# A change to a kernel

A Trainium2 kernel in raw Bass. Each change is traced through the code before it is run; then its result is given, and at the end why.

## The kernel

This version passes the check below. Parts that the changes do not touch are left out, as marked.

~~~python
import numpy as np
import concourse.bass as bass
from concourse import mybir
from contextlib import ExitStack
def attention_and_mixture(nc, x, wa, wp, ba, bv, bp, tab, wqk, wgv, wo, ident_in, mask_in, out):
    F32, F32R, BF = mybir.dt.float32, mybir.dt.float32r, mybir.dt.bfloat16
    ALU, ACT, AX = mybir.AluOpType, mybir.ActivationFunctionType, mybir.AxisListType
    B, T, C = x.shape
    P = 128
    NT = T // P
    ROUNDS = wa.shape[0]
    UNITS = ROUNDS * B
    LAST = UNITS + 3
    EPS = 1e-5
    HA, DA = 16, C // 16
    GA = 4
    SA = HA // GA
    SCALE_A = float(1.0 / np.sqrt(np.float32(DA)))
    SPLITS_Q = (0, 1, 0, 1, 2, 0)
    SPLITS_K = (0, 0, 1, 1, 0, 2)
    NSP = len(SPLITS_Q)
    ROWS_P1 = 96
    ROWS_P2 = ROWS_P1 + 2
    HF, DF, E = 8, 64, wo.shape[0] // 64
# ... lines 25 to 27 left out
    PAIRS = HF // 2
    NG = 2 * HF * E
    NX = E * DF
    ZCH = [(0, 128), (128, 256), (256, NX)]
# ... lines 32 to 43 left out
    with ctx:
# ... lines 45 to 48 left out
        class Signal:
            def __init__(self, name, per, unit=1, times=UNITS):
                self.sem = ctx.enter_context(nc.semaphore(name))
                self.per, self.unit, self.times = per, unit, times
                self.first = per * unit
            def at(self, j, n, lag=0):
                value = j * self.first + ((1 - lag) * self.per + n) * self.unit
                return min(max(value, 0), (self.times + 1) * self.first)
# ... lines 57 to 65 left out
        xl = sb("xl", [P, NT, C])
        xr = sb("xr", [P, NT, C])
        xn = sb("xn", [P, NT, C])
        xnT = sb("xnT", [C, T])
# ... lines 70 to 74 left out
        parts = sb("parts", [P, 2, 3, T], BF)
        Qs = sb("Qs", [ROWS_P2, HA, T], BF)
        Ks = sb("Ks", [ROWS_P2, HA, T], BF)
        Vs = sb("Vs", [P, NT, HA, DA + 1])
# ... lines 79 to 87 left out
        wqk_s = sb("wqk_s", [P, 2 * HF * DF])
        wgv_s = sb("wgv_s", [P, NG + NX])
        wo_s = sb("wo_s", [P, 3, C])
        Qf = sb("Qf", [P, PAIRS, T])
        Kf = sb("Kf", [P, PAIRS, T])
        Pq = sb("Pq", [P, 2, GF * NT, T])
        gate = sb("gate", [P, E, NT, 2 * HF])
        xv = sb("xv", [P, NT, NX])
# ... lines 96 to 112 left out
        ZT = parts[:, :, :, :].rearrange("p q c t -> p (q c t)").bitcast(F32).rearrange("p (c t) -> p c t", c=3)
        S1 = [pb("S1a"), pb("S1b"), pb("S1c")]
# ... lines 115 to 117 left out
        M0_USES = ["rows1",
                   "rows2", "ZT1", "F out",
                   "rows3", "A xnT", "A qp",
                   "A kp",
                   "A yNT", "F xnT", "F gate1", "F gate3", "F k0", "F k1",
                   "rows0", "F k2", "F k3"]
        M1_USES = ["YT6",
# ... lines 125 to 129 left out
                   "YT4", "F gate0", "F gate2", "F q0", "F q1",
                   "YT5", "F q2", "F q3"]
        N_BANKS = [NA_B] * SA + [NF_B] * SF
        NS = SA + SF
        STEPS = NA_B
        F_STEPS = [(6, 8), (6, 9), (7, 6), (7, 8)]
        V_STEPS = [(s, b) for s, bs in ((1, (8, 9)), (2, (1, 3, 5, 8)), (3, (0, 2, 4, 7)), (4, (0, 1, 3, 4, 5, 6, 7)),
                                        (5, (0, 1, 2)))
                   for b in bs]
        N1 = sum(N_BANKS)
        AHEAD = 2
        BEFORE2 = [sum(N_BANKS[:s]) for s in range(NS)]
        BEFORE1 = [sum(N_BANKS[i % NS] for i in range(AHEAD, AHEAD + s)) for s in range(NS)]
        m0_filled = Signal("m0_filled", len(M0_USES), times=LAST)
        m0_drained = Signal("m0_drained", len(M0_USES), times=LAST)
        m1_filled = Signal("m1_filled", len(M1_USES), times=LAST)
        m1_drained = Signal("m1_drained", len(M1_USES), times=LAST)
        s1_filled = Signal("s1_filled", N1, times=LAST)
        s1_read = Signal("s1_read", SA * NA_B, times=LAST)
        s2_filled = Signal("s2_filled", N1, times=LAST)
# ... lines 150 to 160 stand in the diff
        resA_stored = Signal("resA_stored", 1, 16)
        resF_stored = Signal("resF_stored", 1, 16)
        wa_loaded = Signal("wa_loaded", 4, 16)
        scattered = Signal("scattered", 2 * NSP, 16)
        rowsA_in = Signal("rowsA_in", 2 * SA, 16)
        maxF_ready = Signal("maxF_ready", SF * NF_B)
        expF_done = Signal("expF_done", SF * NF_B)
        resA_ready = Signal("resA_ready", 1)
        resF_ready = Signal("resF_ready", 1)
        varA_ready = Signal("varA_ready", 1)
        varF_ready = Signal("varF_ready", 1)
        rstdA_ready = Signal("rstdA_ready", 1)
        rstdF_ready = Signal("rstdF_ready", 1)
        xnA_ready = Signal("xnA_ready", 1)
        xnF_ready = Signal("xnF_ready", 1)
        rot_ready = Signal("rot_ready", 2)
        part0_ready = Signal("part0_ready", 2)
        rest1_ready = Signal("rest1_ready", 2)
        part1_ready = Signal("part1_ready", 2)
        part2_ready = Signal("part2_ready", 2)
# ... lines 181 to 200 left out
        def place(k, use):
            uses = M0_USES if use in M0_USES else M1_USES
            if k == UNITS + 1:
                late = [u for u in uses if u in ("ZT0", "ZT1", "ZT2", "F out")]
# ... lines 205 to 215 left out
            signal = m0_drained if use in M0_USES else m1_drained
            return signal.sem, signal.at(k, place(k, use))
        def steps_of_output(k):
            return ((3, 9), (4, 1)) if k == UNITS + 1 else ((1, 9), (2, 1))
        def s1_free(k, n):
            if n <= 0:
                return (s1_read.sem, s1_read.at(k, n, 0))
            slot = max(i for i in range(NS) if BEFORE1[i] < n)
            group, b = (slot + AHEAD) % NS, n - BEFORE1[slot]
            if group >= SA:
                return expF_done.sem, expF_done.at(k, (group - SA) * NF_B + b, 2)
            done = sum(N_BANKS[(i + AHEAD) % NS] for i in range(slot) if (i + AHEAD) % NS < SA) + b
            return s1_read.sem, s1_read.at(k, done)
        def parts_of(j):
            return dict(a=0 <= j - 1 < UNITS, f=0 <= j - 2 < UNITS, f_end=0 <= j - 3 < UNITS, a_prep=0 <= j < UNITS,
                        f_prep=0 <= j - 1 < UNITS)
        block = ctx.enter_context(nc.Block())
        @block.sync
        def _(sp):
# ... lines 235 to 252 stand in the diff
                    for i in range(2):
                        sp.dma_start(Qs[ROWS_P1 + i:ROWS_P1 + i + 1, GA * group:GA * group + GA, :],
                                     mrowA[i * GA * NT:(i + 1) * GA * NT, :]).then_inc(rowsA_in.sem, 16)
                if f_end:
                    sp.wait_ge(resA_ready.sem, resA_ready.at(j, 1, 2))
                    sp.dma_start(xr[:, :, :], stream(j - 3)).then_inc(xrF_loaded.sem, 16)
                if a:
                    rows(1)
# ... lines 261 to 271 stand in the diff
                    sp.wait_ge(resF_ready.sem, resF_ready.at(j, 1, 3))
                    sp.dma_start(stream(j - 3), res[:, :, :]).then_inc(resF_stored.sem, 16)
# ... lines 274 to 286 stand in the diff
                                         parts[:, qk, order[r], :]).then_inc(scattered.sem, 16)
                if a:
                    sp.wait_ge(resA_ready.sem, resA_ready.at(j, 1, 1))
                    sp.dma_start(stream(j - 1), res[:, :, :]).then_inc(resA_stored.sem, 16)
                if a_prep:
                    rows(0)
            for j in range(LAST):
                iteration(j, **parts_of(j))
            sp.wait_ge(resF_stored.sem, resF_stored.at(UNITS - 1, 1))
        @block.tensor
        def _(pe):
            for s in (m0_filled, m1_filled, s1_filled, s2_filled, y_filled):
                pe.sem_inc(s.sem, s.first)
            pe.wait_ge(consts_loaded.sem, 16 * NSET)
            pe.wait_ge(dve_init.sem, dve_init.per)
            pe.wait_ge(consts_cast.sem, consts_cast.per)
            def iteration(j, a, f, f_end, a_prep, f_prep):
                def skip(use):
                    pe.wait_ge(*free_for(j, use))
                    pe.sem_inc(is_full(use), 1)
                    pe.sem_inc(is_free(use), 1)
                def pass1(slot, b):
                    group, n = (slot + AHEAD) % NS, BEFORE1[slot] + b + 1
                    t = S1[(n - 1) % len(S1)]
                    if group >= SA and b % GF:
                        return
                    if not (a if slot < 2 else f if slot < 6 else a_prep):
                        if b == 0:
                            pe.wait_ge(*s1_free(j, n - 1))
                            pe.sem_inc(s1_filled.sem, N_BANKS[group])
                            if group < SA:
                                pe.sem_inc(s1_read.sem, N_BANKS[group])
                        return
                    if group == 0 and b == 0:
                        pe.wait_ge(scattered.sem, scattered.at(j, 2 * NSP))
# ... lines 322 to 328 stand in the diff
                            nc.tensor.matmul(t[:, col:col + keys], Qs[0:ROWS_P1, hh, qt * P:keys],
                                             Ks[0:ROWS_P1, hh, 0:keys], start=True, stop=False)
                            last = nc.tensor.matmul(t[:, col + qt * P:col + keys], identb[:, :], maskb[:, :],
                                                    start=False, stop=True)
                        last.then_inc(s1_filled.sem, 1)
                    else:
# ... lines 335 to 340 stand in the diff
                    n = BEFORE2[slot] + b + 1
                    t = S2[(n - 1) % len(S2)]
                    if not (a if slot < SA else f):
                        if b == 0:
                            pe.wait_ge(exps_done.sem, exps_done.at(j, n - 1))
# ... lines 346 to 351 stand in the diff
                    if slot < SA:
                        for h, kt, col in BANKS_A2[b]:
                            hh = GA * slot + h
                            last = nc.tensor.matmul(t[:, col:col + T - kt * P], Ks[0:ROWS_P2, hh, kt * P:kt * P + P],
                                                    Qs[0:ROWS_P2, hh, kt * P:T], start=True, stop=True)
                    else:
                        pe.wait_ge(expF_done.sem, expF_done.at(j, NF_B * (slot - SA) + b + 1, 2))
                        for kt in range(NT):
                            last = nc.tensor.transpose(t[:, kt * P:kt * P + P], Pq[:, slot % 2, b, kt * P:kt * P + P],
                                                       ident[:, :])
                    last.then_inc(s2_filled.sem, 1)
                def has_values(slot):
                    return f_end if slot == 0 else a if slot <= SA else f
                def values(slot, kt):
                    group = (slot - 1) % NS
                    if not has_values(slot):
                        if kt == 0:
                            pe.wait_ge(y_copied.sem, y_copied.at(j, slot))
                            pe.sem_inc(y_filled.sem, 1)
# ... lines 371 to 374 left out
                    if group < SA:
# ... lines 376 to 380 left out
                        for h in range(GA):
                            b, col = next((b, c) for b in range(NA_B) for hh, t, c in BANKS_A2[b] if (hh, t) == (h, kt))
                            last = nc.tensor.matmul(Y[32 * h:32 * h + DA + 1, kt * P:T], Vs[:, kt, GA * group + h, :],
                                                    PT[:, group % 2, b, col:col + T - kt * P],
                                                    start=(kt == 0), stop=(kt == NT - 1), tile_position=(0, 32 * h))
                    else:
                        if kt == 0:
                            pe.wait_ge(exps_done.sem, exps_done.at(j, BEFORE2[slot]))
# ... lines 389 to 396 left out
                def rows(group):
                    use = f"rows{group}"
                    if not (a_prep if group == 0 else a):
# ... lines 400 to 406 left out
                def value_transposes(slot):
                    use = f"YT{(slot - 2) % NS}"
                    if not (f_end if slot < 2 else a if slot < 2 + SA else f):
                        return skip(use)
                    pe.wait_ge(y_copied.sem, y_copied.at(j, slot))
                    pe.wait_ge(*free_for(j, use))
                    t = bank(use)
                    for i in range(NT):
                        last = nc.tensor.transpose(t[:, i * P:(i + 1) * P], ySB[:, i * P:(i + 1) * P], ident[:, :])
                    last.then_inc(is_full(use), 1)
                def xn_transposes(use, has):
                    if not has:
                        return skip(use)
                    if use == "A xnT":
                        pe.wait_ge(xnA_ready.sem, xnA_ready.at(j, 1))
                    else:
                        pe.wait_ge(xnF_ready.sem, xnF_ready.at(j, 1, 1))
                    pe.wait_ge(*free_for(j, use))
                    t = bank(use)
                    for i in range(NT):
                        last = nc.tensor.transpose(t[:, i * P:(i + 1) * P], xn[:, i, :], ident[:, :])
                    last.then_inc(is_full(use), 1)
                def a_project(use):
                    if not a_prep:
                        return skip(use)
                    if use == "A q":
                        pe.wait_ge(wa_loaded.sem, wa_loaded.at(j, 4))
                        pe.wait_ge(*drained(j, "A xnT"))
# ... lines 435 to 437 left out
                    nc.tensor.matmul(t[:, :], wa_s[:, w, :], xnT[:, :], start=True, stop=True).then_inc(is_full(use), 1)
                def a_project_values():
                    if not a_prep:
# ... lines 441 to 443 left out
                    for i in range(NT):
                        last = nc.tensor.matmul(t[:, i * C:(i + 1) * C], xnT[:, i * P:(i + 1) * P], wa_s[:, 4, :],
# ... lines 446 to 456 left out
                def a_output():
                    if not a:
                        return skip("A out")
                    pe.wait_ge(xrA_loaded.sem, xrA_loaded.at(j, 3, 1))
                    pe.wait_ge(*drained(j, "A yNT"))
                    pe.wait_ge(*free_for(j, "A out"))
                    t = bank("A out")
                    for i in range(NT):
                        last = nc.tensor.matmul(t[:, i * C:(i + 1) * C], yT[:, i * P:(i + 1) * P], wp_s[:, :],
                                                start=True, stop=True)
                    last.then_inc(is_full("A out"), 1)
                def f_project(p):
                    for i, use in enumerate((f"F q{p}", f"F k{p}")):
                        if not f_prep:
                            skip(use)
                            continue
                        pe.wait_ge(*free_for(j, use))
                        t = bank(use)
                        w0 = i * HF * DF + p * P
                        nc.tensor.matmul(t[:, :], wqk_s[:, w0:w0 + P], xnT[:, :], start=True,
                                         stop=True).then_inc(is_full(use), 1)
                def f_gates(i):
                    use = f"F gate{i}"
                    if not f_prep:
# ... lines 481 to 486 stand in the diff
                                     start=True, stop=True).then_inc(is_full(use), 1)
                def z_transposes(c):
                    use = f"ZT{c}"
                    if not f_end:
                        return skip(use)
                    if c == 0:
                        pe.wait_ge(z_acc.sem, z_acc.at(j, HF - 1, 3))
                    lo, hi = ZCH[c]
                    pe.wait_ge(*free_for(j, use))
                    t = bank(use)
                    for i in range(NT):
                        zi = Z[:, i, :, :].rearrange("p e d -> p (e d)")
                        last = nc.tensor.transpose(t[0:hi - lo, i * P:(i + 1) * P], zi[:, lo:hi], ident[:, :])
                    last.then_inc(is_full(use), 1)
                def f_output():
                    if not f_end:
                        return skip("F out")
                    pe.wait_ge(*drained(j, "ZT2"))
                    pe.wait_ge(*drained(j, "ZT1"))
                    pe.wait_ge(*free_for(j, "F out"))
                    t = bank("F out")
                    for i in range(NT):
                        for c, (lo, hi) in enumerate(ZCH):
                            last = nc.tensor.matmul(t[:, i * C:(i + 1) * C], ZT[0:hi - lo, c, i * P:(i + 1) * P],
                                                    wo_s[0:hi - lo, c, :], start=(c == 0), stop=(c == 2))
# ... lines 512 to 517 stand in the diff
                        if b < N_BANKS[slot]:
                            pass2(slot, b)
# ... lines 520 to 526 stand in the diff
                        if at == (2, 6):
                            a_project("A q")
                        if at == (2, 7):
                            a_project("A qp")
                        if at == (3, 4):
                            a_project("A k")
                            a_project("A kp")
                        if at == (5, 3):
                            a_project_values()
                        if at == (5, 2):
# ... lines 537 to 553 stand in the diff
                            z_transposes(1)
                            z_transposes(2)
                        if at == out_step:
                            f_output()
            for j in range(LAST):
                iteration(j, **parts_of(j))
        @block.scalar
        def _(act):
            for s in (exps_done, expF_done, y_copied, part0_ready, part1_ready, sig_e):
                act.sem_inc(s.sem, s.first)
            act.wait_ge(consts_loaded.sem, 16 * NSET)
            nc.scalar.activation(identb[:, :], ident[:, :], ACT.Copy).then_inc(consts_cast.sem, 1)
            nc.scalar.activation(maskb[:, :], maskf, ACT.Copy).then_inc(consts_cast.sem, 1)
            def iteration(j, a, f, f_end, a_prep, f_prep):
                def drain(use, dst, src):
                    act.wait_ge(*filled(j, use))
                    nc.scalar.activation(dst, src, ACT.Copy).then_inc(is_free(use), 1)
                def exps(slot, b):
                    n = BEFORE2[slot] + b + 1
                    if b == 0:
                        act.wait_ge(y_filled.sem, y_filled.at(j, slot))
                    act.wait_ge(s2_filled.sem, s2_filled.at(j, n))
# ... lines 576 to 584 left out
                def exps_f(slot, b):
# ... lines 586 to 590 left out
                    nc.scalar.activation(Pq[:, g % 2, b, :], S1[(n - 1) % len(S1)][:, :], ACT.Exp,
                                         bias=nmaxF[:, GF * g + h, qt:qt + 1],
                                         accum_out=denF[:, qt, GF * g + h:GF * g + h + 1]).then_inc(expF_done.sem, 1)
                def rows(group):
                    if not (a_prep if group == 0 else a):
                        return
                    act.wait_ge(rowsA_in.sem, rowsA_in.at(j, 2 * group, 1 if group else 0))
                    drain(f"rows{group}", mrowA[:, :], bank(f"rows{group}")[:, :].bitcast(BF)[0:2 * GA * NT, 0:P])
                def part0(qk):
                    act.wait_ge(rot_ready.sem, rot_ready.at(j, qk + 1))
                    if qk == 0:
                        act.wait_ge(scattered.sem, scattered.at(j, 0))
                    nc.scalar.activation(parts[:, qk, 0, :], rot, ACT.Copy).then_inc(part0_ready.sem, 1)
                def part1(qk):
                    act.wait_ge(rest1_ready.sem, rest1_ready.at(j, qk + 1))
                    nc.scalar.activation(parts[:, qk, 1, :], rot2, ACT.Copy).then_inc(part1_ready.sem, 1)
                def f_copies(p):
                    act.wait_ge(expF_done.sem, expF_done.at(j, NF_B * (p + 1), 2))
                    act.wait_ge(*filled(j, f"F q{p}"))
                    nc.scalar.activation(Qf[:, p, :], bank(f"F q{p}")[:, :], ACT.Copy,
                                         scale=SCALE_F).then_inc(is_free(f"F q{p}"), 1)
                    drain(f"F k{p}", Kf[:, p, :], bank(f"F k{p}")[:, :])
                def f_gates(i):
                    use = f"F gate{i}"
                    if i == 0:
                        act.wait_ge(v_mult.sem, v_mult.at(j, v_mult.per, 2))
                    act.wait_ge(*filled(j, use))
                    nc.scalar.activation(gate[:, :, i, :], bank(use)[:, 0:NG].rearrange("p (e g) -> p e g", e=E), ACT.Copy)
                    nc.scalar.activation(xv[:, i, :], bank(use)[:, NG:NG + NX], ACT.Copy).then_inc(is_free(use), 1)
                z_step, out_step = steps_of_output(j)
                for slot in range(NS):
                    for b in range(STEPS):
                        if 2 <= slot < 6 and 1 <= b <= NF_B and f:
                            exps_f(slot, b - 1)
                        if b < N_BANKS[slot] and (a if slot < SA else f):
                            exps(slot, b)
                        at = (slot, b)
                        if b == 8 and (f_end if slot == 0 else a if slot <= SA else f):
                            act.wait_ge(y_filled.sem, y_filled.at(j, slot + 1))
                            nc.scalar.activation(ySB[:, :], Y[:, :], ACT.Copy).then_inc(y_copied.sem, 1)
                        if at == (5, 2) and a:
                            drain("A yNT", yT[:, :], bank("A yNT")[:, :])
                        if b == 3 and (slot + 1) % NS < SA:
                            rows((slot + 1) % NS)
                        if at == (2, 5) and a_prep:
                            act.wait_ge(*filled(j, "A v", 1))
                            act.wait_ge(*filled(j, "F k3", 1))
                            drain("A xnT", xnT[:, :], bank("A xnT")[:, :])
                        if at in ((2, 9), (3, 9)) and a_prep:
# ... lines 640 to 645 stand in the diff
                        if at in F_STEPS and f_prep:
                            f_copies(F_STEPS.index(at))
                        if at == (6, 5) and f_prep:
                            f_gates(0)
                            f_gates(1)
                        if at == (6, 6) and f_prep:
                            f_gates(2)
                            f_gates(3)
                        if at == z_step and f_end:
                            for c in range(3):
                                lo, hi = ZCH[c]
                                if c == 0:
                                    act.wait_ge(scattered.sem, scattered.at(j, 0))
                                drain(f"ZT{c}", ZT[0:hi - lo, c, :], bank(f"ZT{c}")[0:hi - lo, :])
                        if at == (6, 7) and f_prep:
                            act.wait_ge(*drained(j, "F gate2"))
                            act.wait_ge(*drained(j, "F gate3"))
                            nc.scalar.activation(wv_s[:, :, :, :].rearrange("p e t h -> p (e t) h"),
                                                 gate[:, :, :, 0:HF].rearrange("p e t h -> p (e t) h"),
                                                 ACT.Exp, scale=-1.0).then_inc(sig_e.sem, 1)
            for j in range(LAST):
                iteration(j, **parts_of(j))
        @block.vector
        def _(dve):
            for s in (m0_drained, m1_drained, s1_read, maxF_ready, resA_ready, resF_ready, varA_ready, varF_ready, xnA_ready,
# ... lines 671 to 683 stand in the diff
                    for i in range(NT):
                        last = nc.vector.bn_stats(stats[:, i, :], src[:, i, :])
                    last.then_inc(chain.sem, 1)
                    dve.wait_ge(chain.sem, chain.at(j, 1, lag))
                    for i in range(NT):
                        last = nc.vector.bn_aggr(mv[:, i, :], stats[:, i, :])
                    last.then_inc(chain.sem, 1)
                    dve.wait_ge(chain.sem, chain.at(j, 2, lag))
                    nc.vector.tensor_scalar(var_eps[:, :], mv[:, :, 1], EPS, None, ALU.add).then_inc(var_ready.sem, 1)
                def normalise(src, rstd_ready, xn_ready, lag):
                    dve.wait_ge(rstd_ready.sem, rstd_ready.at(j, 1, lag))
                    for i in range(NT):
                        last = nc.vector.tensor_scalar(xn[:, i, :], src[:, i, :], mv[:, i, 0:1], rstd[:, i:i + 1],
                                                       ALU.subtract, ALU.mult)
                    last.then_inc(xn_ready.sem, 1)
                def rotate(qk, half):
                    use = (("A q", "A qp"), ("A k", "A kp"))[qk][half]
                    if qk == 0 and half == 0:
                        dve.wait_ge(wa_loaded.sem, wa_loaded.at(j, 4))
                    if qk and half == 0:
                        dve.wait_ge(part2_ready.sem, part2_ready.at(j, 1))
                    dve.wait_ge(*filled(j, use))
                    nc.vector.scalar_tensor_tensor((rot, rot2)[half], bank(use)[:, :],
                                                   ba_s[:, 2 * qk + half:2 * qk + half + 1], tab_s[:, half, :],
                                                   ALU.add, ALU.mult).then_inc(is_free(use), 1)
                    if half:
                        for use in (("A q", "A qp"), ("A k", "A kp"))[qk]:
                            dve.wait_ge(*drained(j, use))
                        nc.vector.tensor_tensor(rot, rot, rot2, ALU.add).then_inc(rot_ready.sem, 1)
                def a_values():
                    dve.wait_ge(y_filled.sem, y_filled.at(j, SA + 1))
                    dve.wait_ge(*filled(j, "A v"))
                    nc.vector.tensor_tensor(
                        Vs[:, :, :, 0:DA], bank("A v")[:, :].rearrange("p (t h d) -> p t h d", t=NT, h=HA),
                        bv_s[:, :].rearrange("p (h d) -> p h d", h=HA).unsqueeze(1).broadcast_to([P, NT, HA, DA]),
                        ALU.add).then_inc(is_free("A v"), 1)
                def maxima(slot, b):
                    group, n = (slot + AHEAD) % NS, BEFORE1[slot] + b + 1
                    dve.wait_ge(s1_filled.sem, s1_filled.at(j, n))
                    t = S1[(n - 1) % len(S1)]
# ... lines 724 to 739 left out
                def split_maxima(group, lag):
# ... lines 741 to 746 left out
                    dve.wait_ge(*filled(j, f"rows{before}", 1 if group == 1 else 0))
# ... lines 748 to 751 left out
                def a_norm(g):
                    dve.wait_ge(*filled(j, f"YT{g}"))
                    v = bank(f"YT{g}")[:, :].rearrange("p (t h r) -> p t h r", t=NT, h=GA)
                    nc.vector.reciprocal(recA[:, :, :], v[:, :, :, DA]).then_inc(normA_chain.sem, 1)
                    dve.wait_ge(normA_chain.sem, normA_chain.at(j, g + 1, 1))
                    nc.vector.tensor_tensor(
                        yN[:, :, GA * DA * g:GA * DA * (g + 1)].rearrange("p t (h d) -> p t h d", h=GA), v[:, :, :, 0:DA],
                        recA[:, :, :].unsqueeze(3).broadcast_to([P, NT, GA, DA]),
# ... lines 760 to 767 left out
                def f_compare(e):
                    if e == 0:
                        dve.wait_ge(*drained(j, "F gate2"))
                        dve.wait_ge(*drained(j, "F gate3"))
# ... lines 772 to 815 left out
                def f_mix_weights():
                    dve.wait_ge(expF_done.sem, expF_done.at(j, expF_done.per, 2))
# ... lines 818 to 824 left out
                def f_mix(g, h, lag):
# ... lines 826 to 831 left out
                    if hh == 1:
                        dve.wait_ge(v_acc.sem, v_acc.at(j, v_acc.per, lag))
                    if hh > 2:
                        dve.wait_ge(z_acc.sem, z_acc.at(j, hh - 2, lag))
                    nc.vector.tensor_tensor(ztmp[:, hh % 2, :, :, :] if hh else Z[:, :, :, :],
                                            y[:, :, h:h + 1, :].broadcast_to([P, NT, E, DF]),
                                            wz[:, :, :, hh].rearrange("p e t -> p t e").unsqueeze(3).broadcast_to([P, NT, E, DF]),
                                            ALU.mult).then_inc(z_mult.sem, 1)
                    if h == GF - 1:
                        dve.wait_ge(z_mult.sem, z_mult.at(j, GF * g + GF, lag))
                        dve.sem_inc(is_free(f"YT{SA + g}"), 1)
                def f_output():
                    dve.wait_ge(xrF_loaded.sem, xrF_loaded.at(j, 1, 3))
                    dve.wait_ge(resA_stored.sem, resA_stored.at(j, 1, 2))
                    dve.wait_ge(*filled(j, "F out"))
                    nc.vector.tensor_tensor(res[:, :, :].rearrange("p t c -> p (t c)"), bank("F out")[:, :],
                                            xr[:, :, :].rearrange("p t c -> p (t c)"), ALU.add).then_inc(resF_ready.sem, 1)
                    dve.wait_ge(resF_ready.sem, resF_ready.at(j, 1, 3))
                    dve.sem_inc(is_free("F out"), 1)
                z_step, out_step = steps_of_output(j)
                for slot in range(NS):
# ... lines 853 to 858 stand in the diff
                        at = (slot, b)
                        if b in (1, 3) and slot in (0, 1, 6, 7) and (f if slot > 1 else f_end):
                            if (slot, b) == (6, 1):
                                f_mix_weights()
                            f_mix((slot - 2) % NS - SA, b // 2, 3 if slot < 2 else 2)
                        if at == (1, 6) and a_prep:
                            dve.wait_ge(xlA_loaded.sem, xlA_loaded.at(j, 1))
                            variances(xl, lnA_chain, varA_ready, 0)
                        if at in ((2, 6), (2, 7), (3, 5), (3, 6)) and a_prep:
                            rotate(*divmod(((2, 6), (2, 7), (3, 5), (3, 6)).index(at), 2))
                        if at == (1, 9) and a_prep:
                            normalise(xl, rstdA_ready, xnA_ready, 0)
                        if at == (5, 9) and f_prep:
                            normalise(res, rstdF_ready, xnF_ready, 1)
                        if at == (5, 3) and a_prep:
                            a_values()
                        if at == (5, 5) and a:
                            a_output()
                        if at in ((6, 7), (6, 8)) and f_prep:
                            for e in ((0, 1), (2, 3, 4))[b - 7]:
                                f_compare(e)
                        if at in ((6, 9), (7, 0)) and f_prep:
                            f_count(slot - 6)
                        if at in ((7, 1), (7, 2), (7, 9)) and f_prep:
                            f_sigmoid((1, 2, 9).index(b))
                        if at in V_STEPS and f:
                            f_value_product(*divmod(V_STEPS.index(at), E))
                        if at == out_step and f_end:
                            f_output()
                        if at == (5, 7) and f_prep:
                            variances(res, lnF_chain, varF_ready, 1)
                        if b == 0 and 2 <= slot < 2 + SA and a:
                            a_norm(slot - 2)
            for j in range(LAST):
                iteration(j, **parts_of(j))
        @block.gpsimd
# ... lines 895 to 900 stand in the diff
                    pool.wait_ge(exps_done.sem, exps_done.at(j, BEFORE2[slot] + b + 1))
                    tiles = PT[:, slot % 2, b, :].rearrange("p (k c) -> p k c", c=P)
                    if len(BANKS_A2[b]) == 2:
                        v, pattern = tiles[:, 0::BANKS_A2[b][1][2] // P, :], [[0, 2], [1, P]]
                    else:
                        v, pattern = tiles[:, 0, :], [[1, P]]
                    last = nc.gpsimd.affine_select(out=v, in_=v, compare_op=ALU.is_ge, fill=0.0, base=0,
                                                   pattern=pattern, channel_multiplier=-1)
                    last.then_inc(masked.sem, 1)
                def deviations(var_ready, rstd_ready, lag):
                    pool.wait_ge(var_ready.sem, var_ready.at(j, 1, lag))
                    nc.gpsimd.tensor_tensor(rstd[:, :], var_eps[:, :], minus_half[:, :], ALU.pow).then_inc(rstd_ready.sem, 1)
                def rest1(qk):
                    pool.wait_ge(part0_ready.sem, part0_ready.at(j, qk + 1))
                    nc.gpsimd.tensor_tensor(rot2, rot, parts[:, qk, 0, :], ALU.subtract).then_inc(rest1_ready.sem, 1)
                def part2(qk):
                    pool.wait_ge(part1_ready.sem, part1_ready.at(j, qk + 1))
                    nc.gpsimd.tensor_tensor(parts[:, qk, 2, :], rot2, parts[:, qk, 1, :],
                                            ALU.subtract).then_inc(part2_ready.sem, 1)
# ... lines 920 to 937 left out
                for slot in range(NS):
                    for b in range(STEPS):
# ... lines 940 to 942 left out
                        if at == (1, 6) and a_prep:
                            deviations(varA_ready, rstdA_ready, 0)
                        if at in ((2, 9), (3, 9)) and a_prep:
                            rest1(slot - 2)
                        if at in ((3, 3), (4, 3)) and a_prep:
                            part2(slot - 3)
                        if at == (4, 8) and a:
                            pool.wait_ge(xrA_loaded.sem, xrA_loaded.at(j, 3, 1))
                            pool.wait_ge(resF_stored.sem, resF_stored.at(j, 1, 3))
                            nc.gpsimd.tensor_tensor(res[:, :, :], xr[:, :, :],
# ... lines 953 to 956 left out
                        if at == (5, 7) and f_prep:
# ... lines 958 to 962 left out
def kernel(L0_attn_a_x, L0_attn_a_wq, L0_attn_a_bq, L0_attn_a_wk, L0_attn_a_bk, L0_attn_a_wv, L0_attn_a_bv, L0_attn_a_wp,
# ... lines 964 to 968 left out
    B, T, C = x.shape
# ... lines 970 to 991 left out
    E, _, DH = Wv.shape
    HE = L0_ffn_Ws.shape[1]
    gates = np.concatenate([np.asarray(w).reshape(C, HE // E, E) for w in (L0_ffn_Ws, L0_ffn_Wd)], 1)
    arrays = {
# ... lines 996 to 1002 left out
        "wqk": np.concatenate([np.asarray(L0_ffn_Wq), np.asarray(L0_ffn_Wk)], 1),
        "wgv": np.concatenate([gates.transpose(0, 2, 1).reshape(C, 2 * HE), Wv.transpose(1, 0, 2).reshape(C, E * DH)], 1),
        "wo": Wo.reshape(E * DH, C),
# ... lines 1006 to 1012 left out
    args.append(nc.dram_tensor("out_x", (B, T, C), mybir.dt.float32, kind="ExternalOutput").ap())
# ... lines 1014 to 1016 left out
~~~

## The check

Each version is built for the chip and then run in the instruction-level simulator with its race detector on. The run must end, and the outputs must be finite and agree with the reference within bounds. A version can fail by a data race, a semaphore race, a deadlock, NaN or inf, wrong values, a read of memory that it has not written, or a refusal by the build. The simulator fills memory that was never written with NaN and refuses most reads of bytes that still belong to an earlier tile.

## Change 1, to the kernel above

~~~diff
--- before.py
+++ after.py
@@ -150,11 +150,13 @@
         exps_done = Signal("exps_done", N1, times=LAST)
         y_filled = Signal("y_filled", NS, times=LAST)
         y_copied = Signal("y_copied", NS, times=LAST)
-        NSET = 6
+        NSET = 2
         consts_loaded = Signal("consts_loaded", NSET, 16)
-        x_copied = Signal("x_copied", B, 16)
+        weights_loaded = Signal("weights_loaded", 4, 16)
+        ones_ready = Signal("ones_ready", 1)
+        rows_zeroed = Signal("rows_zeroed", 2)
         consts_cast = Signal("consts_cast", 2)
-        dve_init = Signal("dve_init", 6)
+        dve_init = Signal("dve_init", 3)
         xlA_loaded = Signal("xlA_loaded", 1, 16)
         xrA_loaded = Signal("xrA_loaded", 3, 16)
         xrF_loaded = Signal("xrF_loaded", 1, 16)
@@ -235,18 +237,12 @@
             for s in (xlA_loaded, xrA_loaded, xrF_loaded, resA_stored, resF_stored, wa_loaded, scattered,
                       rowsA_in):
                 sp.sem_inc(s.sem, s.first)
-            for b in range(B):
-                sp.dma_start(out[b], x[b]).then_inc(x_copied.sem, 16)
             sp.dma_start(ident[:, :], ident_in).then_inc(consts_loaded.sem, 16)
             sp.dma_start(maskf, mask_in).then_inc(consts_loaded.sem, 16)
-            sp.dma_start(wqk_s[:, :], wqk).then_inc(consts_loaded.sem, 16)
-            sp.dma_start(wgv_s[:, :], wgv).then_inc(consts_loaded.sem, 16)
-            sp.dma_start(wo_s[:, 0:2, :], wo[0:256, :].rearrange("(c p) n -> p c n", p=P)).then_inc(consts_loaded.sem, 16)
-            sp.dma_start(wo_s[0:NX - 256, 2, :], wo[256:NX, :]).then_inc(consts_loaded.sem, 16)
-            sp.wait_ge(x_copied.sem, 16 * B)
-            sp.wait_ge(dve_init.sem, dve_init.per)
             def stream(u):
                 return out[u % B].rearrange("(t p) c -> p t c", p=P)
+            def stream_in(u):
+                return (x if u < B else out)[u % B].rearrange("(t p) c -> p t c", p=P)
             def iteration(j, a, f, f_end, a_prep, f_prep):
                 def rows(group):
                     sp.wait_ge(*drained(j, f"rows{group}"))
@@ -261,11 +257,16 @@
                 if a_prep:
                     sp.wait_ge(xnA_ready.sem, xnA_ready.at(j, 1, 1))
                     sp.wait_ge(resF_stored.sem, resF_stored.at(j, 1, 4))
-                    sp.dma_start(xl[:, :, :], stream(j)).then_inc(xlA_loaded.sem, 16)
+                    sp.dma_start(xl[:, :, :], stream_in(j)).then_inc(xlA_loaded.sem, 16)
                     sp.wait_ge(*drained(j, "A v", 1))
                     for dst, src in ((wa_s, wa), (ba_s, ba), (bv_s, bv), (tab_s, tab)):
                         dst = dst[:, :] if len(dst.shape) == 2 else dst[:, :, :]
                         sp.dma_start(dst, src[j // B]).then_inc(wa_loaded.sem, 16)
+                if j == 0:
+                    sp.dma_start(wqk_s[:, :], wqk).then_inc(weights_loaded.sem, 16)
+                    sp.dma_start(wgv_s[:, :], wgv).then_inc(weights_loaded.sem, 16)
+                    sp.dma_start(wo_s[:, 0:2, :], wo[0:256, :].rearrange("(c p) n -> p c n", p=P)).then_inc(weights_loaded.sem, 16)
+                    sp.dma_start(wo_s[0:NX - 256, 2, :], wo[256:NX, :]).then_inc(weights_loaded.sem, 16)
                 if a:
                     rows(2)
                 if f_end:
@@ -274,13 +275,15 @@
                 if a:
                     sp.wait_ge(resF_ready.sem, resF_ready.at(j, 1, 3))
                     sp.wait_ge(resA_ready.sem, resA_ready.at(j, 1, 2))
-                    sp.dma_start(xr[:, :, :], stream(j - 1)).then_inc(xrA_loaded.sem, 16)
+                    sp.dma_start(xr[:, :, :], stream_in(j - 1)).then_inc(xrA_loaded.sem, 16)
                     sp.dma_start(wp_s[:, :], wp[(j - 1) // B]).then_inc(xrA_loaded.sem, 16)
                     sp.dma_start(bp_s[:, :], bp[(j - 1) // B]).then_inc(xrA_loaded.sem, 16)
                     rows(3)
                 if a_prep:
+                    if j == 0:
+                        sp.wait_ge(rows_zeroed.sem, rows_zeroed.per)
                     sp.wait_ge(s2_filled.sem, s2_filled.at(j, BEFORE2[SA]))
-                    for qk, (dst, order) in enumerate(((Qs, SPLITS_Q), (Ks, SPLITS_K))):
+                    for qk, (dst, order) in enumerate(((Qs, SPLITS_Q), (Ks, SPLITS_K))[:1 if j < 2 else 2]):
                         sp.wait_ge(part2_ready.sem, part2_ready.at(j, qk + 1))
                         for r in range(NSP):
                             sp.dma_start(dst[DA * r:DA * r + DA, :, :],
@@ -322,7 +325,8 @@
                     if group == SA and b == 0:
                         pe.wait_ge(*drained(j, "F q3", 1))
                         pe.wait_ge(*drained(j, "F k3", 1))
-                    pe.wait_ge(*s1_free(j, (n if group < SA else n + 1) - len(S1)))
+                    alone = group >= SA and j == UNITS + 1
+                    pe.wait_ge(*s1_free(j, (n if group < SA or alone else n + 1) - len(S1)))
                     if group < SA:
                         for h, qt, col in BANKS_A1[b]:
                             hh, keys = GA * group + h, (qt + 1) * P
@@ -335,6 +339,8 @@
                         pair, qt = group - SA, b // GF
                         for h in range(GF):
                             own = slice(DF * h, DF * h + DF)
+                            if alone and h:
+                                pe.wait_ge(*s1_free(j, n + h - len(S1)))
                             nc.tensor.matmul(S1[(n - 1 + h) % len(S1)][:, :], Qf[own, pair, qt * P:qt * P + P],
                                              Kf[own, pair, :], start=True, stop=True).then_inc(s1_filled.sem, 1)
                 def pass2(slot, b):
@@ -346,6 +352,8 @@
                             pe.sem_inc(s2_filled.sem, N_BANKS[slot])
                             pe.sem_inc(exps_done.sem, N_BANKS[slot])
                         return
+                    if b == 0 and slot == 0:
+                        pe.wait_ge(ones_ready.sem, 1)
                     if b == 0 and slot < SA:
                         pe.wait_ge(rowsA_in.sem, rowsA_in.at(j, 2 * slot + 2, 1))
                     pe.wait_ge(exps_done.sem, exps_done.at(j, n - len(S2)))
@@ -481,6 +489,7 @@
                         return skip(use)
                     pe.wait_ge(*free_for(j, use))
                     if i == 0:
+                        pe.wait_ge(weights_loaded.sem, 16 * weights_loaded.per)
                         pe.wait_ge(*drained(j, "F xnT"))
                     t = bank(use)
                     nc.tensor.matmul(t[:, 0:NG + NX], xnT[:, i * P:(i + 1) * P], wgv_s[:, :],
@@ -512,6 +521,14 @@
                     last.then_inc(is_full("F out"), 1)
                 z_step, out_step = steps_of_output(j)
                 for slot in range(NS):
+                    early = j == 1 and slot == SA + 2
+                    if early:
+                        value_transposes(slot)
+                        xn_transposes("F xnT", f_prep)
+                        for i in range(NT):
+                            f_gates(i)
+                        for p in range(PAIRS // 2):
+                            f_project(p)
                     for b in range(STEPS):
                         if b < N_BANKS[(slot + AHEAD) % NS]:
                             pass1(slot, b)
@@ -520,7 +537,7 @@
                         if b % 2 == 1 and b < 2 * NT:
                             values(slot, b // 2)
                         at = (slot, b)
-                        if b == 0:
+                        if b == 0 and not early:
                             value_transposes(slot)
                         if at == (2, 4):
                             xn_transposes("A xnT", a_prep)
@@ -537,17 +554,17 @@
                             a_y_transposes()
                         if at == (5, 4):
                             a_output()
-                        if at == (6, 1):
+                        if at == (6, 1) and not early:
                             xn_transposes("F xnT", f_prep)
                         if b == 3 and (slot + 1) % NS < SA:
                             rows((slot + 1) % NS)
-                        if at == (6, 5):
+                        if at == (6, 5) and not early:
                             f_gates(0)
                             f_gates(1)
-                        if at == (6, 6):
+                        if at == (6, 6) and not early:
                             f_gates(2)
                             f_gates(3)
-                        if at in F_STEPS:
+                        if at in F_STEPS and not early:
                             f_project(F_STEPS.index(at))
                         if at == z_step:
                             z_transposes(0)
@@ -640,6 +657,14 @@
                             part0(slot - 2)
                         if at in ((3, 3), (4, 3)) and a_prep:
                             part1(slot - 3)
+                        if at == (4, 4) and a_prep and j < 2:
+                            if j == 0:
+                                act.wait_ge(rows_zeroed.sem, rows_zeroed.per)
+                            act.wait_ge(s2_filled.sem, s2_filled.at(j, BEFORE2[SA]))
+                            act.wait_ge(part2_ready.sem, part2_ready.at(j, 2))
+                            for r in range(NSP):
+                                nc.scalar.dma_start(Ks[DA * r:DA * r + DA, :, :],
+                                                    parts[:, 1, SPLITS_K[r], :]).then_inc(scattered.sem, 16)
                         if at == (6, 1) and f_prep:
                             act.wait_ge(*filled(j, "A v"))
                             drain("F xnT", xnT[:, :], bank("F xnT")[:, :])
@@ -671,13 +696,9 @@
                       xnF_ready, rot_ready, nmb_ready, v_mult, z_mult, lnA_chain, lnF_chain, maxA_chain,
                       normA_chain, pick_chain, mix_chain):
                 dve.sem_inc(s.sem, s.first)
-            nc.vector.memset(Qs[:, :, :], 0.0).then_inc(dve_init.sem, 1)
-            nc.vector.memset(Ks[:, :, :], 0.0).then_inc(dve_init.sem, 1)
             nc.vector.memset(Y[:, :], 0.0).then_inc(dve_init.sem, 1)
             nc.vector.memset(Vs[:, :, :, :], 1.0).then_inc(dve_init.sem, 1)
             nc.vector.memset(minus_half[:, :], -0.5).then_inc(dve_init.sem, 1)
-            dve.wait_ge(dve_init.sem, 5)
-            nc.vector.memset(Ks[ROWS_P1:ROWS_P2, :, :], 1.0).then_inc(dve_init.sem, 1)
             dve.wait_ge(dve_init.sem, dve_init.per)
             def iteration(j, a, f, f_end, a_prep, f_prep):
                 def variances(src, chain, var_ready, lag):
@@ -853,6 +874,8 @@
                     nxt = (slot + 1) % NS
                     if nxt < SA and (a if nxt else a_prep):
                         split_maxima(nxt, 1 if nxt else 0)
+                    if j == 0 and slot == SA:
+                        nc.vector.memset(Ks[ROWS_P1:ROWS_P2, :, :], 1.0).then_inc(ones_ready.sem, 1)
                     for b in range(STEPS):
                         if b < N_BANKS[(slot + AHEAD) % NS] and (a if slot < 2 else f if slot < 6 else a_prep):
                             maxima(slot, b)
@@ -895,6 +918,8 @@
         def _(pool):
             for s in (rstdA_ready, rstdF_ready, outA_chain, rest1_ready, part2_ready, masked, v_acc, z_acc):
                 pool.sem_inc(s.sem, s.first)
+            for rows in (Qs, Ks):
+                nc.gpsimd.memset(rows[32:ROWS_P1, :, :], 0.0).then_inc(rows_zeroed.sem, 1)
             pool.wait_ge(dve_init.sem, dve_init.per)
             def iteration(j, a, f, f_end, a_prep, f_prep):
                 def mask(slot, b):
~~~

### Trace

1. Diff, hunk by hunk.
 - Signals: `NSET` 6 to 2, `x_copied` gone, `weights_loaded`, `ones_ready`, `rows_zeroed` new, `dve_init` 6 to 3.
 - SP prologue: the copy of `x` to `out`, four weight loads and two waits go; `stream_in` is added.
 - SP iteration: `xl` and `xr` read `stream_in`; weights load at j == 0; the K scatter leaves SP for j < 2; there is a `rows_zeroed` wait.
 - PE: `alone` splits the S1 wait; `ones_ready` and `weights_loaded` waits; the `early` block at j == 1, slot 6.
 - ACT: K scatter by DMA at (4,4) for j < 2.
 - DVE: the Qs/Ks memsets go; ones are written at j == 0, slot 4.
 - Pool: memset of rows 32:96 of Qs and Ks.

2. Who writes Qs and Ks now? `xnT` is [C, T] and transposes of `xn[:, i, :]` fill a full bank of NT*C, so C = 128 and DA = 8. Scatter r writes rows 8r..8r+7, so r = 0..5 covers 0..47. Pool zeroes 32..95. Union: 0..95, exactly what pass1 reads (`0:ROWS_P1`). Rows 96, 97 of Ks get 1.0 from DVE, and those of Qs come from the `rowsA_in` DMAs, four heads per group. Pass2 reads 0..97. Nothing is left unwritten.

3. Do the zeros overwrite scattered rows 32..47? At j = 0 both SP and ACT wait `rows_zeroed.sem` >= 2 before the first scatter, and Pool increments it once per memset. PE waits `scattered.at(j, 12)` before group 0, so it is ordered behind the zeros as well. Later scatters follow on both queues. Closed.

4. Are the ones ready? The memset bumps `ones_ready` to 1; PE waits for 1 in pass2 slot 0, past the `if not a` return, first at j = 1. No scatter or pass1 touches rows 96, 97 of Ks. Start partition 96 was already used for the same memset.

5. Is the Pool memset legal? Operand `[32:96]` is 64 partitions from 32 in SBUF, bf16, no PSUM. The quadrant start matches rules that are stated; the Trainium skill does not say whether an instruction starting at 32 may span 64 partitions. This remains a residual risk of a refusal, not a shown fault.

6. Scattered semaphore with two issuers. For j = 0, SP posts 6 x 16 and ACT 6 x 16, total 192 = 12 x 16 = `first`. Initial value 192; PE waits 384 at j = 0, 576 at j = 1. Part0 waits `at(j, 0)`, which is 192 and then 384: always whole iterations, so no partial sum can satisfy a wait (the Trainium skill's "Why a DMA increments its semaphore by 16" demands the full count). Can j+1 increments arrive before PE's wait at slot 6 of j? Both issuers first wait `s2_filled.at(j+1, BEFORE2[SA])`, which PE reaches later. Closed.

7. Does ACT's DMA read finished `parts[:, 1, *]`? ACT writes part 0 at (3,9) and part 1 at (4,3); Pool waits `part1_ready`, then writes part 2 and bumps `part2_ready`; ACT waits `part2_ready.at(j, 2)`. All three are behind a completion semaphore. Overwriting later: part0(0) waits the whole scatter; the qk = 1 write follows in ACT order. Old Ks readers: s2_filled through slot 3 covers pass2 of unit j-1, and its group-3 pass1 in slot 1 precedes that on PE.

8. Can ACT hang at (4,4)? At j = 1 `s2_filled` needs pass2 of slots 0..3, whose last bank needs only exps from slot 3, already issued by ACT. At j = 0 those are PE skips. `part2_ready` needs DVE (3,6), Pool (3,9) and (4,3), all fed by ACT steps at or before (4,3). No cycle.

9. The DRAM side. For u < B, `stream_in` reads `x`, which nobody writes, so the copy is not needed. For u >= B it reads `out`; the wait `resF_stored.at(j, 1, 4)` means unit j-4 is stored. This was the wait before the change as well, and B = 4 fits the lag. The `xr` load for unit j-1 follows the one iteration later on SP. F reads `stream(j - 3)`, which holds the attention store, unchanged. SP lost `dve_init`, but wrote only Qs and Ks among the buffers memset there; step 3 replaces it.

10. Weights. Four loads give 64; PE waits 16*4 in gate 0, only when f_prep, first at j = 1. Projections follow gates in both orders; `wo_s` is read from j = 3. `ident` and `maskf` are the two loads left in `consts_loaded`: 32 = 16*NSET.

11. Early block, bank order. M0 list: F xnT, gate1, gate3, k0, k1, rows0. M1: YT4, gate0, gate2, q0, q1, YT5. Early issues YT4, xnT, gates 0..3, q0, k0, q1, k1: the same order in each bank. At slot 6 every old call is guarded; slot 7 has `early` false, so projections 2 and 3 still run at (7,6) and (7,8). No use is dropped or doubled.

12. Does the early block deadlock, as PE holds back slot 6's pass1? YT4 is a skip (f false at j = 1). `xnF_ready` comes from DVE (5,9); at j = 1 DVE has no F maxima in slot 5, and its A inputs (`A v`, `A out`) come from PE slot 5. ACT drains xnT at (6,1), gates at (6,5) and (6,6), q0/k0 at (6,8). With f false ACT has no exps or Y copy in slot 6. `v_mult.at(1, per, 2)` equals `first`, and `expF_done.at(1, ., 2)` is at most `first`: both met. DVE waits for `s1_filled` in slot 6, but nothing ACT needs lies behind it. PE is released.

13. `alone`, j = UNITS+1. Old wait: n+1-3 before both matmuls. New: n-3 for h = 0, and `n + h - len(S1)` = n-2 for h = 1. Each matmul waits for its own slot's previous user. At slot 2 the previous A groups are skipped; real readers were drained at the slot 6 skip of the iteration before, which waits on all of slot 5's `expF_done`. No bank is reused early.

14. Weighing. No race, unwritten read, miscount or cycle follows from the printed lines. The riskiest new access is ACT's K scatter against Pool's zeros and the older Ks readers; `act.wait_ge(rows_zeroed.sem, ...)` and the `s2_filled` wait close it. The 32:96 memset span is the remaining doubt, for a build refusal. The expected result is a pass.

Verdict before the run: it passes the check (chance of passing: 77 in 100).

### Result

The version was refused by the build.

~~~text
AssertionError: Memset output 0 (Qs) accesses 64 partitions starting at partition 32; an SBUF/PSUM operand of a non-DMA instruction must start at partition 0 (up to 128 partitions), 64 (up to 64) or 32 or 96 (up to 32)
  line 1039, in kernel: attention_and_mixture(nc, *args)
  line 917, in attention_and_mixture: @block.gpsimd
  line 922, in _: nc.gpsimd.memset(rows[32:ROWS_P1, :, :], 0.0).then_inc(rows_zeroed.sem, 1)
~~~

## Trying a fix

Step 5 raised this span as a doubt. The message settles it: the Pool memset of `rows[32:ROWS_P1, :, :]` covers 96 - 32 = 64 partitions from 32, where at most 32 may follow; `Ks` has the same slip. Starting at 0 permits all 96 and leaves `rows_zeroed` at 2.

~~~diff
--- before.py
+++ after.py
@@ -920,5 +920,5 @@
                 pool.sem_inc(s.sem, s.first)
             for rows in (Qs, Ks):
-                nc.gpsimd.memset(rows[32:ROWS_P1, :, :], 0.0).then_inc(rows_zeroed.sem, 1)
+                nc.gpsimd.memset(rows[0:ROWS_P1, :, :], 0.0).then_inc(rows_zeroed.sem, 1)
             pool.wait_ge(dve_init.sem, dve_init.per)
             def iteration(j, a, f, f_end, a_prep, f_prep):
~~~

Both memsets now start at 0 and span 96 partitions, a permitted form. Rows 0 to 31 are newly zeroed, but the first scatters on SP and ACT already wait for both increments, so no scattered row is lost. The ones in rows 96 and 97 stay untouched. No count or allocation changes. The remaining risk is a fault in the early block, the split S1 wait or the two-issuer scatter that the refusal hid. Chance of passing: 85 in 100.

The patched version passed the check.

The run confirms that start 0 with 96 partitions builds and that the rest of the change passes with it; the patched version was not run on a chip. The patch cures the fault for the check. It gives up only the narrower span, since rows 0 to 31 are zeroed and then overwritten by the scatters. Memsets of `32:64` and `64:96`, with `rows_zeroed` raised to 4, would also be of a permitted form for the build, which no run tested.

## Why change 1 failed

The deciding rule comes from the build's message: the start partition of a non-DMA operand in SBUF or PSUM limits how many partitions it may cover.

Before the change, the zeros came from `nc.vector.memset(Qs[:, :, :], 0.0)` and its twin for `Ks`, each from partition 0 over 98 partitions. The memset of ones, `Ks[ROWS_P1:ROWS_P2, :, :]`, starts at 96 and covers 2.

On a chip. The build refuses this version, so no program exists and nothing reaches a chip.

The trace in hindsight. Step 5 reached the place but did not decide it. It counted "64 partitions from 32", accepted the start, and set the span aside as "a residual risk of a refusal, not a shown fault", and the verdict still leaned to a pass. The code gave reason for suspicion: the two zero memsets moved from start 0 to start 32 with a span crossing partition 64. With the rule known, `ROWS_P1 = 96` was enough to foresee the refusal.

Step 9 says "B = 4 fits the lag". `resF_stored.at(j, 1, 4)` does amount to unit j-4 stored, but the value of `B` is not printed, so that closure rested on an assumed shape. The run of the patched version showed no fault there. The order argument of step 3 holds for the wider span too.

To carry over. When a change gives a memset or any other non-DMA instruction an SBUF or PSUM operand with a new partition range, check start and length together: from 0 up to 128, from 64 up to 64, from 32 or 96 up to 32. A start at a multiple of 32 is not enough.
